# A change to a kernel

A Trainium2 kernel in raw Bass. Each change is traced through the code before it is run; then its result is given, and at the end why.

## The inputs

The reference program's inputs, by name, type and shape:

~~~text
x: float32 [16, 224, 512]
ctx_768: float32 [16, 750, 384]
L0_xattn_Wq: float32 [512, 512]
L0_xattn_bq: float32 [512]
L0_xattn_Wk: float32 [512, 384]
L0_xattn_bk: float32 [512]
L0_xattn_Wv: float32 [512, 384]
L0_xattn_bv: float32 [512]
L0_xattn_Wo: float32 [512, 512]
L0_xattn_bo: float32 [512]
L0_ffn_w1: float32 [8, 512, 256]
L0_ffn_b1: float32 [8, 256]
L0_ffn_w2: float32 [8, 256, 512]
L0_ffn_b2: float32 [8, 512]
L0_ffn_centroids: float32 [8, 512]
L0_ffn_w_route: float32 [8, 512]
~~~

## The kernel

This version passes the check below. Parts that the changes do not touch are left out, as marked.

~~~python
from contextlib import ExitStack
import concourse.bass as bass
from concourse import mybir
F32 = mybir.dt.float32
F32R = mybir.dt.float32r
ALU = mybir.AluOpType
ACT = mybir.ActivationFunctionType
AX = mybir.AxisListType
P = 128
B, NQ, D = 16, 224, 512
NKV, C = 750, 384
H, HD = 16, 32
SCALE = 1.0 / float(HD) ** 0.5
# ... lines 14 to 25 left out
RSQRT_SEED = float(0x5F3759DF)
RSQRT_STEPS = 12
SCRATCH = {}
def rsqrt(dve, done, before, src, eps, guard, v, y, tmp, first=0, last=RSQRT_STEPS):
    steps = [lambda: dve.tensor_scalar(v, src, eps, None, guard),
             lambda: dve.tensor_scalar(y.bitcast(I32), v.bitcast(I32), 1, None, ALU.logical_shift_right),
             lambda: dve.tensor_scalar(y.bitcast(I32), y.bitcast(I32), -1.0, RSQRT_SEED, ALU.mult, ALU.add)]
    for _ in range(3):
        steps += [lambda: dve.tensor_tensor(out=tmp, in0=y, in1=y, op=ALU.mult),
                  lambda: dve.scalar_tensor_tensor(out=tmp, in0=tmp, scalar=-0.5, in1=v, op0=ALU.mult, op1=ALU.mult),
                  lambda: dve.scalar_tensor_tensor(out=y, in0=tmp, scalar=1.5, in1=y, op0=ALU.add, op1=ALU.mult)]
# ... lines 37 to 51 left out
MAXIMA = ("X0", "X1", "X2")
# ... lines 53 to 58 left out
E, DE = 8, 256
# ... lines 60 to 64 left out
TILES = (2 * B * NQ + E * (P - 1)) // P
LC = TILES + 1
DUMP = B * NQ
W_PIECES = 2 * E
PE_LOW = 6
DVE_LOW = W_PIECES - PE_LOW
ACT_EARLY = E + 3
XG, YO = 6, 4
CHUNK = 8
CHUNKS = TT // CHUNK
HALF_TOKENS = B * NQ // 2
WIDE = D + 4
MASKED = -1e30
GAP_STEP = 8
C_LOADS = 4 + GH
def bank_plan():
    order = [("xT0", 0, 0), ("xT1", 0, 1), ("rw", 0, 2)]
    for g in range(-2, GROUPS + LAST):
        t, b = g % NG, g // NG
        if t == 0:
            order += [("X0", g + 1, None), ("K0", g + 2, 4), ("V4", b, 0), ("Q", g + 2, 4), ("X1", g + 1, None),
                      ("den", g - 1, 4), ("K1", g + 2, 0), ("V5", b, 1), ("Q", g + 3, 4), ("X2", g + 1, None),
# ... lines 87 to 94 stand in the diff
        elif t == 3:
            order += [("Q", g + 2, 1), ("mT", g, 2), ("V1", b + 1, 3), ("X0", g + 1, None), ("K0", g + 2, 4),
                      ("X1", g + 1, None), ("K1", g + 2, 4), ("yT0", b - 1, 1), ("yT1", b - 1, 0),
                      ("den", g - 1, 2), ("V2", b + 1, 4), ("X2", g + 1, None), ("V3", b + 1, 4),
                      ("mT", g + 1, 1)]
        if g == GROUPS - 1:
            order.append(("b1", 0, MB - 1))
    by_group = ("Q", "K0", "K1", "den", "mT") + MAXIMA
    units, ahead, used, reduced = {}, {}, [0] * MB, [0] * MB
    for kind, n, bank in order:
        if not 0 <= n < (GROUPS if kind in by_group else B):
            continue
        if kind in MAXIMA:
# ... lines 108 to 117 left out
def expert_phase(nc, x1_d, w1, b1, w2, b2, centroids, w_route, ident_d, gates_dram, out):
    x, ctxT, wqT, bq, wkT, bk, wvT, bv, woT, bo, ident, x1 = SCRATCH["attention"]
    with ExitStack() as es:
# ... lines 121 to 133 left out
        rows = nc.dram_tensor("rows_d", (2 * DUMP + YO, WIDE), F32, kind="Internal").ap()
# ... lines 135 to 167 left out
        here[0] = zone_end = max(here[0], zone_c + 4 * E * D + 2 * (2 * TT * P + TT * LC))
        bq_s, bk_s, bv_s = sb("bq_s", [P, NG]), sb("bk_s", [P, NG]), sb("bv_s", [P, NG])
        id_s = sb("id_s", [P, P])
# ... lines 171 to 181 left out
        assert here[0] <= nc.sbuf_top
        in_a, end_a = region(start)
        w1_h, w1_l = in_a("w1_h", [P, E, DC, DE], F32R), in_a("w1_l", [P, E, DC, DE], F32R)
        b1_hl, ones_r = in_a("b1_hl", [P, E, DE], F32R), in_a("ones_r", [P, P], F32R)
        b1_s, lane = in_a("b1_s", [P, 2 * E]), in_a("lane", [P, 1])
        iota, token, upper_half = in_a("iota", [P, P]), in_a("token", [P, TT]), in_a("upper_half", [P, TT])
        token16 = in_a("token16", [P, TT], F16)
        assert end_a[0] <= last_at
        table_t, table_x = in_a("table_t", [P, LC], I32), in_a("table_x", [P, LC], I32)
        which, which_i = in_a("which", [1, LC]), in_a("which_i", [1, LC], I32)
        count, tiles_f = in_a("count", [P, E], I32), in_a("tiles_f", [P, E])
        ends, bases = in_a("ends", [P, E]), in_a("bases", [P, E])
# ... lines 194 to 199 stand in the diff
        w2_l, w2_h = in_b("w2_l", [P, E, 2, D], F32R), in_b("w2_h", [P, E, 2, D], F32R)
        after_w2 = end_b[0]
        xg, y_raw = in_b("xg", [P, XG, WIDE]), in_b("y_raw", [P, 2, D])
        hid, hTs = in_b("hid", [P, 2, DE]), in_b("hTs", [P, 2, 2, 2, P], F32R)
        assert end_b[0] <= zone_c
        in_q, end_q = region(q_own_at)
        b1_th, b1_tl = in_q("b1_th", [2 * E, P], F32R), in_q("b1_tl", [2 * E, P], F32R)
        assert end_q[0] <= q_own_at + 2 * NQ * 4
        in_t, end_t = region(after_w2)
        zero, gate4 = in_t("zero", [YO, WIDE]), in_t("gate4", [P, TT, 2, 4])
        first_of_at = end_t[0]
        first_of, cand = in_t("first_of", [P, TT, E]), in_t("cand", [P, TT, E])
# ... lines 212 to 214 left out
        going = in_t("going", [P, E, 2 * TT])
        totals_at = end_t[0]
        run, prod, slot = in_t("run", [P, E, 2 * TT]), in_t("prod", [P, E, 2 * TT]), in_t("slot", [P, E, 2 * TT])
        after_totals = end_t[0]
        spot, spot_i, low_i = in_t("spot", [P, 2, TT]), in_t("spot_i", [P, 2, TT], I32), in_t("low_i", [P, 2, TT], I32)
        row16, tile16 = in_t("row16", [P, P, CHUNK], F16), in_t("tile16", [P, LC, TT], F16)
        hot_tok1 = in_t("hot_tok1", [P, LC, TT], F16)
        assert end_t[0] <= zone_c
        in_l, end_l = region(zone_c - 96)
        late_v, late_y, late_t = in_l("late_v", [P, 2, QT]), in_l("late_y", [P, 2, QT]), in_l("late_t", [P, 2, QT])
        assert end_t[0] <= zone_c - 96 and end_l[0] <= zone_c
        in_e, end_e = region(totals_at)
# ... lines 227 to 233 stand in the diff
        xTs_at = end_c[0]
        xTs = in_c("xTs", [P, 2, 2, DC, P], F32R)
        y_out = in_c("y_out", [P, YO, D])
        assert end_c[0] <= zone_end
        in_h, end_h = region(xTs_at)
        hot_row, hot_tok0 = in_h("hot_row", [P, 2 * CHUNKS, P, CHUNK], F16), in_h("hot_tok0", [P, LC, TT], F16)
        hot_tok = (hot_tok0, hot_tok1)
        in_m, end_m = region(xTs_at + 2 * CHUNKS * P * CHUNK)
        minus_one = in_m("minus_one", [P, P], F32R)
        assert end_h[0] <= zone_end
        S = es.enter_context(nc.psum_tensor("S", [P, SB, 512], F32))
        O = es.enter_context(nc.psum_tensor("O", [P, 512], F32))
# ... lines 246 to 253 left out
        x_in, res_in, x1_out, xn_out = sem("x_in"), sem("res_in"), sem("x1_out"), sem("xn_out")
# ... lines 255 to 275 left out
        made, zeroed, masks = sem("made"), sem("zeroed"), sem("masks")
        b1_hi, b1_both = sem("b1_hi"), sem("b1_both")
        gate_out, need_done, safe = sem("gate_out"), sem("need_done"), sem("safe")
# ... lines 279 to 281 left out
        route, gap_exp = sem("route"), sem("gap_exp")
        place, sums_full = sem("place"), sem("sums_full")
# ... lines 284 to 290 left out
        added = [sem(f"added{n}") for n in range(YO)]
# ... lines 292 to 308 left out
        def wait_full(eng, kind, n):
            bank, count, _ = UNITS[kind, n]
            eng.wait_ge(misc_full[bank], count + 1)
# ... lines 312 to 337 left out
        with nc.Block() as block:
            @block.sync
            def _(sp):
# ... lines 341 to 347 left out
                def load_x(b):
                    if b:
                        wait_full(sp, "xT1", b - 1)
                    sp.dma_start(x_ln[0:QP, :, :], xv[b]).then_inc(x_in, 16)
                def load_res(b):
                    if b == B - 1:
                        wait_full(sp, "xT1", b)
# ... lines 355 to 370 left out
                def store_x1(b):
# ... lines 372 to 375 left out
                    sp.dma_start(x1v[b], residual_of(b)[0:QP, :, :]).then_inc(x1_out, 16)
# ... lines 377 to 404 left out
                def stack_k_low(g):
# ... lines 406 to 409 left out
                    wait_free(sp, "K1", g)
# ... lines 411 to 425 left out
                def put_max(g):
                    if not 0 <= g < GROUPS:
                        return
                    wait_free(sp, "mT", g)
# ... lines 430 to 435 left out
                for dst, src in ((id_s[:, :], ident), (bq_s[:, :], bq), (bv_s[:, :], bv),
# ... lines 437 to 450 left out
                def before(g):
# ... lines 452 to 456 left out
                    if g == GROUPS:
                        sp.wait_ge(zeroed, 1)
# ... lines 459 to 501 left out
                wait_full(sp, "O1", B - 1)
                sp.dma_start(b2_all[:, :, :], b2.rearrange("(a e) n -> a e n", a=1).broadcast_to([P, E, D])
                             ).then_inc(b2_in, 16)
                sp.wait_ge(route, 15)
                for i in range(2):
                    sp.dma_start(gates_of[i], gate4[0:QP, :, i, :]).then_inc(gate_out, 16)
                sp.wait_ge(need_done, 1)
                for i in range(1, TILES):
                    counts = [sp.value_load(need[0:1, n, i:i + 1], min_val=16, max_val=16 * (TILES + 1)) for n in range(YO)]
                    for n in range(YO):
                        sp.wait_ge(added[n], counts[n])
                    sp.sem_inc(safe, 1)
                sp.wait_ge(x1_out, 16 * B)
                for n in range(YO):
                    sp.wait_ge(added[n], 16 * (len(range(n, TILES, YO)) + 1))
            @block.gpsimd
            def _(pool):
# ... lines 519 to 524 left out
                def add_step(g, i):
# ... lines 526 to 531 left out
                    if i == 0:
                        if g >= 2:
                            wait_full(pool, "den", g - 2)
                        pool.tensor_tensor(out=total, in0=tiles[0], in1=tiles[1], op=ALU.add).then_inc(sum_step, 1)
                    else:
                        pool.wait_ge(sum_step, 5 * g + i)
                        pool.tensor_tensor(out=total, in0=total, in1=tiles[half], op=ALU.add).then_inc(sum_step, 1)
# ... lines 539 to 542 left out
                def add_bo(b):
# ... lines 544 to 549 left out
                    for qt in range(QT):
                        x = residual_of(b)[0:QP, qt, :]
                        pool.tensor_tensor(out=x, in0=x, in1=bo_s[0:QP, :], op=ALU.add).then_inc(bo_added, 1)
                def ln_rsqrt(b):
# ... lines 554 to 559 left out
                    pool.tensor_scalar(ve[0:QP, :], mv[0:QP, :, 1], EPS, None, ALU.add).then_inc(newton, 1)
# ... lines 561 to 568 left out
                    pool.tensor_scalar(rtmp[0:QP, :], rtmp[0:QP, :], -0.5, 1.5, ALU.mult, ALU.add).then_inc(newton, 1)
# ... lines 570 to 573 left out
                def y_rsqrt(b):
# ... lines 575 to 581 left out
                    pool.tensor_scalar(v, m[:, :, 1], EPS, None, ALU.add).then_inc(newton2, 1)
# ... lines 583 to 590 left out
                    pool.tensor_scalar(tmp, tmp, -0.5, 1.5, ALU.mult, ALU.add).then_inc(newton2, 1)
# ... lines 592 to 602 left out
                    pool.tensor_scalar(sq, sq, float(D), NORM_EPS2, ALU.mult, ALU.max).then_inc(newton2, 1)
# ... lines 604 to 610 left out
                    pool.tensor_scalar(tmp, tmp, -0.5, 1.5, ALU.mult, ALU.add).then_inc(newton2, 1)
# ... lines 612 to 622 left out
                def constants():
                    wait_full(pool, "K1", GROUPS - 1)
# ... lines 625 to 631 left out
                    pool.memset(b1_hl[:, :, :].bitcast(F32), 0.0).then_inc(zeroed, 1)
                def after(g):
# ... lines 634 to 639 left out
                    wait_full(pool, "den", GROUPS - 1)
                    pool.memset(zero[:, :], 0.0).then_inc(zeroed, 1)
                    pool.memset(gate4[:, :, :, :], 0.0).then_inc(zeroed, 1)
# ... lines 643 to 650 left out
                    pool.iota(tile16[:, :, :], [[1, LC], [0, TT]], base=0, channel_multiplier=0,
# ... lines 652 to 654 left out
                    pool.tensor_tensor(out=token16[:, :], in0=token[:, :], in1=upper_half[:, :], op=ALU.add).then_inc(made, 1)
# ... lines 656 to 694 left out
                def add_rows(i):
# ... lines 696 to 698 left out
                    pool.indirect_dma_start(out=out[:, :],
                                            out_offset=bass.IndirectOffsetOnAxis(ap=table_t[:, i:i + 1], axis=0),
                                            in_=y_out[:, i % YO, :], in_offset=None, bounds_check=DUMP - 1,
                                            oob_is_err=False, compute_op=ALU.add).then_inc(added[i % YO], 16)
                pool.wait_ge(zeroed, 3)
                for n in range(YO):
                    pool.dma_start(rows[2 * DUMP + n:2 * DUMP + n + 1, :], zero[n:n + 1, :]).then_inc(added[n], 16)
                for n in range(YO):
                    pool.wait_ge(added[n], 16)
                pool.wait_ge(gate_out, 32)
                pool.wait_ge(x1_out, 16 * B)
# ... lines 710 to 718 left out
            def _(act):
                def w_split(dst, raw, scale, n):
                    act.wait_ge(w_in[n], 16)
                    act.activation(*heads_apart(dst, raw, n), ACT.Copy, scale=scale).then_inc(w_hi, 1)
                def ctx_hi_part(b, c):
                    act.wait_ge(ctx_in[c], 16 * (b + 1))
                    if b and c == 0:
                        wait_full(act, "K1", NG * b - 1)
                        wait_full(act, "V5", b - 1)
                    act.activation(ctx_h[:, c, :], ctx_r[:, c, :], ACT.Copy).then_inc(ctx_hi, 1)
# ... lines 729 to 732 left out
                def ln_apply(b):
# ... lines 734 to 736 left out
                    for qt in range(QT):
                        act.activation(x_ln[0:QP, qt, :], x_ln[0:QP, qt, :], ACT.Identity, bias=shift[0:QP, qt:qt + 1],
                                       scale=rstd[0:QP, qt:qt + 1]).then_inc(xn_done, 1)
                def xT_part(b, i):
# ... lines 741 to 745 left out
                    act.activation(xT_h[:, 2 * i:2 * i + 2, :],
                                   bank_of(f"xT{i}", b)[:, 0:2 * NQ].rearrange("p (c n) -> p c n", c=2),
                                   ACT.Copy).then_inc(xT_hi, 1)
# ... lines 749 to 767 left out
                def v_out(b, kt):
# ... lines 769 to 776 left out
                    act.activation(v01[0:KP, kt, :], bank[0:KP, 0:2 * P], ACT.Copy)
                    act.activation(v23[0:KP, b % 2, kt, :], bank[0:KP, 2 * P:4 * P],
                                   ACT.Copy).then_inc(freed(f"V{kt}", b), 1)
                def max_out(g):
                    if not 0 <= g < GROUPS:
                        return
                    wait_full(act, "mT", g)
                    if g:
                        act.wait_ge(m_in, 16 * g)
                    act.activation(mneg[:, :], bank_of("mT", g)[0:GH * QT, 0:QP], ACT.Copy, scale=-1.0).then_inc(freed("mT", g), 1)
# ... lines 787 to 797 left out
                def o_copy(g):
# ... lines 799 to 803 left out
                    act.activation(o_s[:, :], O[:, 0:NQ], ACT.Copy).then_inc(ocopy_done, 1)
                def o_hi(g):
                    if not 0 <= g < GROUPS:
                        return
                    wait_free(act, "den", g)
                    if g >= OS:
                        wait_full(act, "O1", (g - OS) // NG)
                    act.activation(oT_h[:, g % OS, :], o_s[:, :], ACT.Identity,
                                   bias=bv_s[:, g % NG:g % NG + 1]).then_inc(oh_done, 1)
                def keep_parts(b):
                    if not 0 <= b < B:
                        return
                    wait_full(act, "lgs", b)
                    if b:
                        wait_full(act, "lg", b - 1)
                    act.activation(lg_parts[:, :], bank_of("lgs", b)[:, 0:NQ], ACT.Copy).then_inc(freed("lgs", b), 1)
                def y_apply(b):
# ... lines 821 to 823 left out
                    if b < B - 1:
                        act.wait_ge(x1_out, 16 * (b + 1))
# ... lines 826 to 829 left out
                    for qt in range(QT):
                        act.activation(x_res[0:QP, qt, :], residual_of(b)[0:QP, qt, :], ACT.Identity, bias=shift2[0:QP, qt:qt + 1],
                                       scale=scales[:, qt:qt + 1]).then_inc(yn_done, 1)
                def yT_part(b, i):
# ... lines 834 to 838 left out
                    act.activation(y_T[:, 2 * i:2 * i + 2, :],
                                   bank_of(f"yT{i}", b)[:, 0:2 * NQ].rearrange("p (c n) -> p c n", c=2),
                                   ACT.Copy).then_inc(freed(f"yT{i}", b), 1)
# ... lines 842 to 851 left out
                xT_part(0, 1)
                w_split(wv_h, raw_v, 1.0, 2)
                wait_full(act, "rw", 0)
                act.activation(rw_sums[0:QP, :], bank_of("rw", 0)[0:QP, 2 * E * DC:2 * E * (DC + 1)], ACT.Copy)
                act.activation(rw[:, :, 0:2 * E], bank_of("rw", 0)[:, 0:2 * E * DC].rearrange("p (c e) -> p c e", e=2 * E),
                               ACT.Copy).then_inc(freed("rw", 0), 1)
                w_split(wo_h, raw_o, 1.0, 3)
                act.wait_ge(consts, CONSTS)
                def rest_part(k):
                    act.wait_ge(rest_full, k + 1)
                    act.activation(pieces[DVE_LOW + k][2], (HP, Y)[k % 2], ACT.Copy).then_inc(rest_out, 1)
                def w_part(n):
# ... lines 864 to 871 stand in the diff
                    if g == GROUPS:
                        act.wait_ge(kst_in[1], 48 * GH * (GROUPS // 2))
                        act.wait_ge(qst_in[1], 48 * (GROUPS // 2))
# ... lines 875 to 881 stand in the diff
                    exps(g, 0)
                    v_out(b, 4)
                    exps(g, 1)
                    q_hi(g + 2)
                    exps(g, 2)
                    exps(g, 3)
                    ln_apply(b + 1)
                    exps(g, 4)
                    o_copy(g - 1)
                    exps(g, 5)
                    k_hi(g + 2, 1)
                    v_out(b, 5)
                    exps(g, 6)
# ... lines 895 to 901 stand in the diff
                    exps(g, 10)
                    exps(g, 11)
                def second(g, b):
                    k_hi(g + 2, 0)
                    exps(g, 0)
                    exps(g, 1)
                    xT_part(b + 1, 0)
                    o_copy(g - 1)
                    exps(g, 2)
                    exps(g, 3)
                    ctx_high(b + 1)
                    k_hi(g + 2, 1)
# ... lines 914 to 941 left out
                def fourth(g, b):
# ... lines 943 to 945 left out
                    exps(g - 1, 10)
                    exps(g - 1, 11)
                    if b < B:
                        y_apply(b - 1)
                    exps(g, 0)
                    k_hi(g + 2, 0)
                    exps(g, 1)
                    exps(g, 2)
                    exps(g, 3)
                    k_hi(g + 2, 1)
                    o_copy(g - 1)
                    yT_part(b - 1, 0)
# ... lines 958 to 963 stand in the diff
                    v_out(b + 1, 2)
                    exps(g, 7)
                    exps(g, 8)
                    o_hi(g - 1)
                    exps(g, 9)
                    max_out(g + 1)
                    v_out(b + 1, 3)
                    exps(g, 10)
                    exps(g, 11)
# ... lines 973 to 980 stand in the diff
                w_part(ACT_EARLY + 2)
                act.wait_ge(route, GAP_STEP)
                act.activation(gap[0:QP, :], gap[0:QP, :], ACT.Exp).then_inc(gap_exp, 1)
                rest_part(1)
                for n in range(ACT_EARLY + 3, W_PIECES):
                    w_part(n)
                for k in range(2, PE_LOW):
                    rest_part(k)
                def x_high(i):
                    act.wait_ge(t_full, i + 1)
                    if i >= 2:
                        act.wait_ge(h_full, i - 1)
                    act.activation(xTs[:, 0, i % 2, :, :], XT[:, i % 2, :].rearrange("p (c n) -> p c n", n=P),
                                   ACT.Copy).then_inc(xh_done, 1)
# ... lines 995 to 999 left out
                def h_high(i):
# ... lines 1001 to 1003 left out
                    act.activation(hTs[:, 0, i % 2, :, :], ht(i)[:, 0:DE].rearrange("p (c n) -> p c n", n=P),
                                   ACT.Copy).then_inc(hh_done, 1)
                def y_scale(i):
                    act.wait_ge(y_read, i + 1)
                    act.wait_ge(added[i % YO], 16 * (i // YO + 1))
                    act.wait_ge(g_in[i % XG], 16 * (i // XG + 1))
                    act.activation(y_out[:, i % YO, :], y_raw[:, i % 2, :], ACT.Identity,
                                   scale=xg[:, i % XG, D:D + 1]).then_inc(y_done, 1)
# ... lines 1012 to 1024 left out
            def _(dve):
                def w_rest(dst, hi, raw, scale, n):
# ... lines 1027 to 1032 left out
                    dve.scalar_tensor_tensor(out=low, in0=source, scalar=scale, in1=hi[:, :, :],
# ... lines 1034 to 1053 left out
                def q_lo(g):
# ... lines 1055 to 1057 left out
                    dve.scalar_tensor_tensor(out=ql_s[:, g % 2, :], in0=bank_of("Q", g)[:, 0:NQ],
                                             scalar=bq_s[:, g % NG:g % NG + 1], in1=qh_s[:, g % 2, :], op0=ALU.add,
                                             op1=ALU.subtract).then_inc(freed("Q", g), 1)
                def k_lo(g, i):
# ... lines 1062 to 1065 left out
                    dve.scalar_tensor_tensor(out=kl_s[:, g % 2, off:off + w], in0=bank_of(f"K{i}", g)[:, 0:w],
                                             scalar=bk_s[:, g % NG:g % NG + 1], in1=kh_s[:, g % 2, off:off + w],
                                             op0=ALU.add, op1=ALU.subtract).then_inc(freed(f"K{i}", g), 1)
                def maximum(g, m):
# ... lines 1070 to 1075 left out
                    if u < QT:
                        dve.tensor_reduce(mx_parts[0:QP, pair, u, 0:1], M[0:QP, pair, 0:FIRST_KEYS], AX.X,
# ... lines 1078 to 1080 left out
                    dve.tensor_reduce(mx_parts[0:QP, pair, :, 1], both, AX.X, ALU.max).then_inc(max_done, 1)
                def top(g):
                    if not 0 <= g < GROUPS:
                        return
                    if g:
                        wait_full(dve, "mT", g - 1)
                    dve.wait_ge(max_done, 2 * XU * (g + 1))
                    dve.tensor_reduce(mx[0:QP, :], mx_parts[0:QP].rearrange("p j q k -> p (j q) k"), AX.X,
                                      ALU.max).then_inc(top_done, 1)
                def invert(g):
                    if not 0 <= g < GROUPS:
                        return
                    wait_full(dve, "den", g)
                    den = bank_of("den", g)[:, 0:NQ]
                    dve.reciprocal(den, den).then_inc(inverted, 1)
                def normalise(g):
# ... lines 1097 to 1100 left out
                    dve.tensor_tensor(out=o_s[:, :], in0=o_s[:, :], in1=bank_of("den", g)[:, 0:NQ],
                                      op=ALU.mult).then_inc(freed("den", g), 1)
                def o_lo(g):
# ... lines 1104 to 1106 left out
                    dve.scalar_tensor_tensor(out=oT_l[:, g % OS, :], in0=o_s[:, :], scalar=bv_s[:, g % NG:g % NG + 1],
                                             in1=oT_h[:, g % OS, :], op0=ALU.add, op1=ALU.subtract).then_inc(ol_done, 1)
                def residual(b, qt):
# ... lines 1110 to 1114 left out
                    dve.tensor_tensor(out=x, in0=bank_of(f"O{qt}", b)[0:QP, :], in1=x,
                                      op=ALU.add).then_inc(freed(f"O{qt}", b), 1)
                def late_root(b):
# ... lines 1118 to 1121 left out
                    dve.tensor_scalar(v[:, 0, :], var, EPS, None, ALU.add).then_inc(newton2, 1)
                    dve.wait_ge(newton2, n + 1)
                    dve.reciprocal(tmp[:, 0, :], v[:, 0, :]).then_inc(newton2, 1)
# ... lines 1125 to 1127 left out
                    dve.tensor_scalar(v[:, 1, :], tmp[:, 0, :], float(D), NORM_EPS2, ALU.mult, ALU.max).then_inc(newton2, 1)
# ... lines 1129 to 1151 left out
                def last_logits(qt):
# ... lines 1153 to 1162 left out
                    dve.scalar_tensor_tensor(out=kept, in0=pull[0:QP, 0:E], scalar=late_y[0:QP, 1, qt:qt + 1],
                                             in1=pull[0:QP, E:2 * E], op0=ALU.mult, op1=ALU.add
# ... lines 1165 to 1167 left out
                def keep_logits(b, qt):
# ... lines 1169 to 1179 left out
                    dve.scalar_tensor_tensor(out=kept, in0=both[:, 0:E], scalar=length[0:QP, qt:qt + 1], in1=kept,
                                             op0=ALU.mult, op1=ALU.add).then_inc(freed("lg", b) if qt else lg_copied, 1)
# ... lines 1182 to 1188 left out
                dve.tensor_reduce(pick[:, :], id_s[:, :].rearrange("p (c n) -> p n c", n=HD)[:, 0:2 * E, :], AX.X,
                                  ALU.add).then_inc(consts, 1)
                dve.wait_ge(cent_ss, 1)
                rsqrt(dve, newton_c, 0, css[:, :], NORM_EPS2, ALU.max, cve[:, :], cinv[:, :], ctmp[:, :])
                dve.tensor_scalar(rc[0:E, :], rc[0:E, :], cinv[:, 0:1], None, ALU.mult).then_inc(cent_done, 1)
                dve.wait_ge(cent_done, 1)
                dve.tensor_reduce(rw_sum[:, :], rc[:, :], AX.X, ALU.add).then_inc(cent_done, 1)
                w_rest(wq_l, wq_h, raw_q, SCALE, 1)
                xT_rest(0, 0)
                xT_rest(0, 1)
                w_rest(wv_l, wv_h, raw_v, 1.0, 2)
                w_rest(wo_l, wo_h, raw_o, 1.0, 3)
                def w_part(n):
                    src, hi, lo = pieces[n]
                    dve.wait_ge(ew_hi, n + 1)
# ... lines 1204 to 1215 stand in the diff
                                          ALU.is_le).then_inc(masks, 1)
                def first(g, b):
                    maximum(g + 1, 0)
                    maximum(g + 1, 1)
                    k_lo(g + 2, 0)
                    q_lo(g + 2)
                    maximum(g + 1, 2)
                    invert(g - 1)
                    maximum(g + 1, 3)
                    normalise(g - 1)
                    k_lo(g + 2, 1)
                    maximum(g + 1, 4)
# ... lines 1228 to 1231 left out
                    keep_logits(b - 2, 0)
                    keep_logits(b - 2, 1)
                def second(g, b):
                    maximum(g + 1, 0)
                    maximum(g + 1, 1)
                    k_lo(g + 2, 0)
                    maximum(g + 1, 2)
                    xT_rest(b + 1, 0)
                    maximum(g + 1, 3)
                    invert(g - 1)
                    k_lo(g + 2, 1)
                    normalise(g - 1)
# ... lines 1244 to 1250 stand in the diff
                    top(g + 1)
                    residual(b - 1, 1)
                def third(g, b):
                    maximum(g + 1, 0)
                    maximum(g + 1, 1)
                    k_lo(g + 2, 0)
                    maximum(g + 1, 2)
                    y_stats(b - 1)
                    k_lo(g + 2, 1)
                    o_lo(g - 2)
                    maximum(g + 1, 3)
                    q_lo(g + 2)
# ... lines 1263 to 1286 left out
                def over_e(ap):
                    return ap.unsqueeze(2).broadcast_to([QP, TT, E])
# ... lines 1289 to 1291 left out
                gp, g1, g2 = gap[0:QP, :], gate4[0:QP, :, 0, 0], gate4[0:QP, :, 1, 0]
                dve.wait_ge(made, 5)
                wait_free(dve, "lg", B - 1)
                dve.tensor_reduce(m1, lg, AX.X, ALU.max).then_inc(route, 1)
                dve.wait_ge(route, 1)
                dve.tensor_tensor(out=cd, in0=lg, in1=over_e(m1), op=ALU.is_equal).then_inc(route, 1)
                dve.wait_ge(route, 2)
                dve.tensor_tensor(out=cd, in0=cd, in1=ranks, op=ALU.mult).then_inc(route, 1)
                dve.wait_ge(route, 3)
                dve.tensor_reduce(bs, cd, AX.X, ALU.max).then_inc(route, 1)
                dve.wait_ge(route, 4)
                dve.tensor_tensor(out=p1, in0=cd, in1=over_e(bs), op=ALU.is_equal).then_inc(route, 1)
                dve.wait_ge(route, 5)
                dve.scalar_tensor_tensor(out=lg, in0=p1.bitcast(F32), scalar=MASKED, in1=lg, op0=ALU.mult,
                                         op1=ALU.add).then_inc(route, 1)
                dve.wait_ge(route, 6)
                dve.tensor_reduce(m2, lg, AX.X, ALU.max).then_inc(route, 1)
                dve.wait_ge(route, 7)
                dve.tensor_tensor(out=gp, in0=m2, in1=m1, op=ALU.subtract).then_inc(route, 1)
                dve.tensor_tensor(out=cd, in0=lg, in1=over_e(m2), op=ALU.is_equal).then_inc(route, 1)
                dve.wait_ge(route, 9)
                dve.tensor_tensor(out=cd, in0=cd, in1=ranks, op=ALU.mult).then_inc(route, 1)
                dve.wait_ge(route, 10)
# ... lines 1315 to 1334 stand in the diff
                                       0.0, ALU.mult, ALU.add).then_inc(place, 1)
                dve.wait_ge(place, 1)
                dve.tensor_scalar(count[0:QP], runs[:, :, 2 * TT - 1], float(P - 1), None, ALU.add).then_inc(place, 1)
                dve.wait_ge(place, 2)
                dve.tensor_scalar(count[0:QP], count[0:QP], 7, None, ALU.logical_shift_right).then_inc(place, 1)
                dve.wait_ge(place, 3)
                dve.tensor_copy(tiles_f[0:QP], count[0:QP]).then_inc(place, 1)
                dve.wait_ge(place, 4)
                dve.tensor_tensor_scan(ends_q, going[0:QP, 0:E, 1], tiles_f[0:QP], 0.0, ALU.mult, ALU.add).then_inc(place, 1)
                dve.wait_ge(place, 5)
                dve.tensor_tensor(out=bases_q, in0=ends_q, in1=tiles_f[0:QP], op=ALU.subtract).then_inc(place, 1)
                dve.wait_ge(place, 6)
                dve.scalar_tensor_tensor(out=prods, in0=bases_q.unsqueeze(2).broadcast_to([QP, E, 2 * TT]),
                                         scalar=float(P), in1=runs, op0=ALU.mult, op1=ALU.add).then_inc(place, 1)
# ... lines 1349 to 1354 left out
                dve.tensor_reduce(spot[0:QP].rearrange("p i t -> p (i t)"), by_k(slots), AX.X, ALU.add).then_inc(place, 1)
# ... lines 1356 to 1360 left out
                dve.tensor_scalar(spot_i[0:QP], spot_i[0:QP], 7, None, ALU.logical_shift_right).then_inc(place, 1)
# ... lines 1362 to 1365 left out
                def find_columns(i):
                    if i:
                        dve.wait_ge(col_done, 2 * i)
                    dve.tensor_tensor(out=hot_eq[0:QP], in0=tile16[0:QP],
                                      in1=high[0:QP, i, :].unsqueeze(1).broadcast_to([QP, LC, TT]),
                                      op=ALU.is_equal).then_inc(col_done, 1)
                    dve.wait_ge(col_done, 2 * i + 1)
                    dve.tensor_tensor(out=hot_tok[i][0:QP], in0=hot_eq[0:QP],
                                      in1=token16[0:QP, :].unsqueeze(1).broadcast_to([QP, LC, TT]),
                                      op=ALU.mult).then_inc(col_done, 1)
                def find_rows(i, c):
                    tt, n = slice(CHUNK * c, CHUNK * (c + 1)), CHUNKS * i + c
# ... lines 1378 to 1383 stand in the diff
                    find_columns(i)
                    if i:
# ... lines 1386 to 1391 stand in the diff
                dve.wait_ge(place, 16)
                dve.tensor_reduce(which[:, :], past[:, :, :], AX.X, ALU.add).then_inc(place, 1)
                dve.wait_ge(place, 17)
                dve.tensor_copy(which_i[:, :], which[:, :]).then_inc(which_done, 1)
                dve.tensor_tensor(out=past[:, :, :], in0=past[:, :, :],
                                  in1=tiles_f[0:1, 0:E - 1].unsqueeze(1).broadcast_to([1, LC, E - 1]),
# ... lines 1398 to 1410 stand in the diff
                dve.tensor_scalar(later[:, :], seconds, 0.0, None, ALU.not_equal).then_inc(table_step, 1)
                dve.wait_ge(table_step, 1)
                dve.tensor_tensor(out=slot_f[:, :], in0=seconds, in1=slot_f[:, :], op=ALU.add).then_inc(table_step, 1)
                dve.wait_ge(table_step, 3)
                dve.tensor_scalar(empty[:, :], slot_f[:, :], 0.0, float(DUMP - HALF_TOKENS), ALU.is_equal,
                                  ALU.mult).then_inc(table_step, 1)
                dve.tensor_scalar(above[:, :], slot_f[:, :], 0.0, None, ALU.is_gt).then_inc(table_step, 1)
                dve.wait_ge(table_step, 4)
                dve.scalar_tensor_tensor(out=slot_f[:, :], in0=slot_f[:, :], scalar=float(HALF_TOKENS), in1=empty[:, :],
                                         op0=ALU.add, op1=ALU.add).then_inc(table_step, 1)
                dve.wait_ge(table_step, 6)
                dve.tensor_tensor(out=slot_f[:, :], in0=slot_f[:, :], in1=above[:, :], op=ALU.subtract).then_inc(table_step, 1)
                dve.wait_ge(table_step, 7)
                dve.tensor_copy(table_t[:, :], slot_f[:, :]).then_inc(table_step, 1)
                dve.scalar_tensor_tensor(out=table_x[:, :], in0=slot_f[:, :], scalar=2.0, in1=later[:, :],
# ... lines 1426 to 1432 stand in the diff
                    dve.tensor_tensor(out=xTs[:, 1, i % 2, :, :], in0=XT[:, i % 2, :].rearrange("p (c n) -> p c n", n=P),
                                      in1=xTs[:, 0, i % 2, :, :], op=ALU.subtract).then_inc(xl_done, 1)
                def h_low(i):
                    dve.wait_ge(hh_done, i + 1)
                    dve.tensor_tensor(out=hTs[:, 1, i % 2, :, :],
                                      in0=ht(i)[:, 0:DE].rearrange("p (c n) -> p c n", n=P),
                                      in1=hTs[:, 0, i % 2, :, :], op=ALU.subtract).then_inc(hl_done, 1)
                def expert_of(i):
                    return dve.value_load(which_i[0:1, i:i + 1], min_val=0, max_val=E - 1)
                def y_bias(i, e):
                    dve.wait_ge(y_full, i + 1)
                    if i >= 2:
                        dve.wait_ge(y_done, i - 1)
                    dve.tensor_tensor(out=y_raw[:, i % 2, :], in0=Y[:, i % 2, :], in1=b2_all[:, e, :],
                                      op=ALU.add).then_inc(y_read, 1)
                dve.wait_ge(which_done, 1)
                x_low(0)
# ... lines 1450 to 1455 stand in the diff
                        x_low(i + 2)
                    y_bias(i, e)
                    if i + 1 < TILES:
                        e = expert_of(i + 1)
                        h_low(i + 1)
            @block.tensor
            def _(pe):
                def claim(kind, n):
                    bank, count, reduced = UNITS[kind, n]
                    if count:
                        pe.wait_ge(misc_free[bank], count)
                    if reduced:
                        pe.wait_ge(max_done, reduced)
                    return M[:, bank, :], misc_full[bank]
                def transpose_x(b, i):
# ... lines 1471 to 1474 left out
                    for c in range(2):
                        for qt in range(QT):
                            o = c * NQ + qt * QP
                            last = pe.transpose(out[:, o:o + QP], x_ln[0:QP, qt, P * (2 * i + c):P * (2 * i + c + 1)],
                                                id_s[0:QP, 0:QP])
                    last.then_inc(full, 1)
                def transpose_y(b, i):
# ... lines 1482 to 1485 left out
                    if b == B - 1:
                        source = residual_of(b)
                        wait_free(pe, "O0", b)
                        wait_free(pe, "O1", b)
                    else:
                        pe.wait_ge(yn_done, QT * (b + 1))
                    for c in range(2):
                        for qt in range(QT):
                            o = c * NQ + qt * QP
                            last = pe.transpose(out[:, o:o + QP],
                                                source[0:QP, qt, P * (2 * i + c):P * (2 * i + c + 1)],
                                                id_s[0:QP, 0:QP])
# ... lines 1498 to 1530 left out
                def project_q(g):
# ... lines 1532 to 1534 left out
                    if g % NG == 0:
                        wait_free(pe, "xT0", g // NG)
                        wait_free(pe, "xT1", g // NG)
# ... lines 1538 to 1580 left out
                def transpose_max(g):
                    if not 0 <= g < GROUPS:
                        return
                    out, full = claim("mT", g)
                    pe.wait_ge(top_done, g + 1)
                    pe.transpose(out[0:GH * QT, 0:QP], mx[0:QP, :], id_s[0:QP, 0:QP]).then_inc(full, 1)
# ... lines 1587 to 1617 left out
                def denominators(g):
                    if not 0 <= g < GROUPS:
                        return
                    out, full = claim("den", g)
# ... lines 1622 to 1654 left out
                pe.matmul(out[0:QP, 2 * E * DC:2 * E * (DC + 1)], rw_sum[:, :].broadcast_to([2 * E, QP]), id_s[0:2 * E, 0:2 * E],
                          start=True, stop=True)
                for c in range(DC):
                    last = pe.transpose(out[:, 2 * E * c:2 * E * (c + 1)], rc[:, P * c:P * (c + 1)],
                                        id_s[0:2 * E, 0:2 * E])
# ... lines 1660 to 1663 left out
                def after(g):
                    if g == GROUPS - 1:
                        pe.wait_ge(eb_in, 16)
                        out, full = claim("b1", 0)
                        pe.transpose(out[0:2 * E, 0:P], b1_s[:, :], id_s[:, :]).then_inc(full, 1)
# ... lines 1669 to 1789 left out
                def rest_part(k):
                    _, hi, lo = pieces[DVE_LOW + k]
                    banks, out = ((GH - 1, GH), HP) if k % 2 == 0 else ((0, 1), Y)
                    pe.wait_ge(ew_hi, DVE_LOW + k + 1)
# ... lines 1794 to 1798 left out
                    for h in range(2):
                        pe.matmul(out[:, h, :], id_s[:, :], lo[:, h, :].bitcast(F32), start=True, stop=False)
                        last = pe.matmul(out[:, h, :], minus_one[:, :], hi[:, h, :], start=False, stop=True)
                    last.then_inc(rest_full, 1)
                pe.wait_ge(masks, 2)
                for k in range(2):
                    rest_part(k)
                pe.wait_ge(route, 12)
# ... lines 1807 to 1811 left out
                for i in range(2):
                    pe.wait_ge(col_done, 2 * (i + 1))
                    for c in range(CHUNKS):
                        pe.wait_ge(row_done, CHUNKS * i + c + 1)
                        for k in range(CHUNK * c, CHUNK * (c + 1)):
                            last = pe.matmul(ht(i)[:, 0:LC], hot_row[0:QP, CHUNKS * i + c, :, k % CHUNK],
                                             hot_tok[i][0:QP, :, k], start=k == 0, stop=k == TT - 1)
                        last.then_inc(hot_used, 1)
                def fold_x(i):
# ... lines 1821 to 1824 left out
                    for c in range(DC):
                        last = pe.transpose(XT[:, i % 2, P * c:P * (c + 1)], xg[:, i % XG, P * c:P * (c + 1)], id_s[:, :])
# ... lines 1827 to 1838 left out
                def fold_h(i):
# ... lines 1840 to 1842 left out
                    for j in range(2):
                        last = pe.transpose(ht(i)[:, P * j:P * (j + 1)], hid[:, i % 2, P * j:P * (j + 1)], id_s[:, :])
# ... lines 1845 to 1867 left out
                pe.wait_ge(ew_lo, DVE_LOW)
# ... lines 1869 to 1914 left out
~~~

## The check

Each version is built for the chip and then run in the instruction-level simulator with its race detector on. The run must end, and the outputs must be finite and agree with the reference within bounds. A version can fail by a data race, a semaphore race, a deadlock, NaN or inf, wrong values, a read of memory that it has not written, or a refusal by the build. The simulator fills memory that was never written with NaN and refuses most reads of bytes that still belong to an earlier tile. The race detector takes semaphore waits and drains, with what follows from them, as order. Queue order serves between TensorE's matmuls and transposes, except in the row-tile case below; on another engine it does not order a compute instruction's write after an earlier compute instruction's read, whatever the distance. It also counts as data races, when nothing orders them, two engines on one PSUM bank and 32-partition quadrant, reads included; two matmuls from different row tiles of one tiling mode into one bank and quadrant; and two Pool instructions in which different Q7 cores both read or both write the same 16 partitions, the cores being counted from each operand's start partition. A wait on an engine's compute instruction covers its earlier compute instructions. Most reads of SBUF or PSUM bytes last written under another tensor's name are refused, padding included.

## Change 1, to the kernel above

~~~diff
--- before.py
+++ after.py
@@ -87,8 +87,8 @@
                       ("lgs", b - 2, 1), ("mT", g + 1, 3), ("lg", b - 2, 4)]
         elif t == 1:
             order += [("X0", g + 1, None), ("K0", g + 2, 4), ("X1", g + 1, None), ("xT0", b + 1, 4),
-                      ("K1", g + 2, 1), ("den", g - 1, 0), ("O0", b - 1, 4), ("X2", g + 1, None),
-                      ("O1", b - 1, 4), ("xT1", b + 1, 0), ("mT", g + 1, 2), ("X0", g + 2, None)]
+                      ("K1", g + 2, 1), ("den", g - 1, 0), ("O0", b - 1, 4 if b < B else 0), ("X2", g + 1, None),
+                      ("O1", b - 1, 4 if b < B else 2), ("xT1", b + 1, 0), ("mT", g + 1, 2), ("X0", g + 2, None)]
         elif t == 2:
             order += [("K0", g + 2, 4), ("X1", g + 1, None), ("K1", g + 2, 4), ("Q", g + 2, 0), ("V0", b + 1, 4),
                       ("X2", g + 1, None), ("den", g - 1, 4)]
@@ -194,6 +194,7 @@
         need = in_a("need", [1, YO, LC], I32)
         low, high = in_a("low", [P, 2, TT], F16), in_a("high", [P, 2, TT], F16)
         above = in_a("above", [P, LC])
+        landed = in_a("landed", [1, LC])
         empty, slot_f, later = in_a("empty", [P, LC]), in_a("slot_f", [P, LC]), in_a("later", [P, LC])
         assert end_a[0] <= zone_b
         in_b, end_b = region(zone_b)
@@ -227,7 +228,7 @@
         hot_eq = in_e("hot_eq", [P, LC, TT], F16)
         assert end_e[0] <= after_totals
         in_p, end_p = region(first_of_at)
-        past, landed = in_p("past", [1, LC, E - 1]), in_p("landed", [1, LC])
+        past = in_p("past", [1, LC, E - 1])
         assert end_p[0] <= most_at
         in_c, end_c = region(zone_c)
         b2_all = in_c("b2_all", [P, E, D])
@@ -864,8 +865,13 @@
                     src, hi, lo = pieces[n]
                     act.wait_ge(ew_in[n], 16)
                     act.activation(hi, lo.bitcast(F32), ACT.Copy).then_inc(ew_hi, 1)
+                def negate_identity():
+                    wait_full(act, "O1", B - 1)
+                    act.activation(minus_one[:, :], id_s[:, :], ACT.Copy, scale=-1.0).then_inc(masks, 1)
                 def after(g):
                     if g == GROUPS - 1:
+                        for n in range(3):
+                            w_part(n)
                         wait_full(act, "b1", 0)
                         act.wait_ge(x_full, XU * GROUPS)
                         act.activation(b1_th[:, :], bank_of("b1", 0)[0:2 * E, 0:P], ACT.Copy).then_inc(b1_hi, 1)
@@ -875,7 +881,7 @@
                         act.wait_ge(pv_done, 3 * GROUPS)
                         wait_full(act, "den", GROUPS - 1)
                         act.wait_ge(b1_both, 32)
-                        for n in range(ACT_EARLY):
+                        for n in range(3, ACT_EARLY):
                             w_part(n)
                 def first(g, b):
                     k_hi(g + 2, 0)
@@ -895,7 +901,8 @@
                     exps(g, 7)
                     o_hi(g - 1)
                     q_hi(g + 3)
-                    keep_parts(b - 2)
+                    if b - 2 < B - 1:
+                        keep_parts(b - 2)
                     max_out(g + 1)
                     exps(g, 8)
                     exps(g, 9)
@@ -958,6 +965,8 @@
                     exps(g, 4)
                     yT_part(b - 1, 1)
                     if b == B:
+                        negate_identity()
+                        keep_parts(b - 1)
                         y_apply(b - 1)
                     exps(g, 5)
                     exps(g, 6)
@@ -973,8 +982,6 @@
                 for g in range(-2, GROUPS + LAST):
                     (first, second, third, fourth)[g % NG](g, g // NG)
                     after(g)
-                wait_full(act, "O1", B - 1)
-                act.activation(minus_one[:, :], id_s[:, :], ACT.Copy, scale=-1.0).then_inc(masks, 1)
                 for n in range(ACT_EARLY, ACT_EARLY + 2):
                     w_part(n)
                 rest_part(0)
@@ -1204,12 +1211,13 @@
                     dve.tensor_tensor(out=lo, in0=lo.bitcast(F32), in1=hi, op=ALU.subtract).then_inc(ew_lo, 1)
                 def after(g):
                     if g == GROUPS - 1:
+                        w_part(0)
+                        w_part(1)
                         dve.wait_ge(b1_hi, 1)
                         dve.tensor_tensor(out=b1_tl[:, :], in0=bank_of("b1", 0)[0:2 * E, 0:P], in1=b1_th[:, :],
                                           op=ALU.subtract).then_inc(freed("b1", 0), 1)
                     if g == GROUPS:
-                        for n in range(4):
-                            w_part(n)
+                        w_part(2)
                     if g == GROUPS + 2:
                         dve.wait_ge(made, 8)
                         dve.tensor_scalar(behind[:, :], iota[:, :], float(DUMP + 1), lane[:, 0:1], ALU.add,
@@ -1244,7 +1252,7 @@
                     residual(b - 1, 0)
                     if b == B:
                         y_stats_half(B - 1, 0)
-                        w_part(4)
+                        w_part(3)
                     maximum(g + 1, 4)
                     maximum(g + 1, 5)
                     xT_rest(b + 1, 1)
@@ -1315,20 +1323,13 @@
                 dve.tensor_reduce(bs, cd, AX.X, ALU.max).then_inc(route, 1)
                 dve.wait_ge(route, 11)
                 dve.tensor_tensor(out=p2, in0=cd, in1=over_e(bs), op=ALU.is_equal).then_inc(route, 1)
-                dve.wait_ge(gap_exp, 1)
-                dve.wait_ge(zeroed, 3)
-                dve.wait_ge(x1_out, 16 * B)
-                dve.tensor_scalar(g1, gp, 1.0, None, ALU.add).then_inc(route, 1)
-                dve.wait_ge(route, 13)
-                dve.reciprocal(g1, g1).then_inc(route, 1)
-                dve.wait_ge(route, 14)
-                dve.tensor_tensor(out=g2, in0=gp, in1=g1, op=ALU.mult).then_inc(route, 1)
                 def by_k(ap):
                     return ap.rearrange("p e k -> p k e")
                 sums = XT[0:QP, 1, 0:2 * TT * E]
                 behinds = XT[0:QP, 0, 0:2 * TT * E].rearrange("p (e k) -> p e k", e=E)
                 ends_q, bases_q = ends[0:QP], bases[0:QP]
                 runs, prods, slots = run[0:QP], prod[0:QP], slot[0:QP]
+                dve.wait_ge(x1_out, 16 * B)
                 dve.wait_ge(sums_full, 1)
                 dve.wait_ge(made, 8)
                 dve.tensor_tensor_scan(runs.rearrange("p e k -> p (e k)"), going[0:QP].rearrange("p e k -> p (e k)"), sums,
@@ -1378,6 +1379,14 @@
                     dve.tensor_tensor(out=hot_row[0:QP, n], in0=row16[0:QP],
                                       in1=low[0:QP, i, tt].unsqueeze(1).broadcast_to([QP, P, CHUNK]),
                                       op=ALU.is_equal).then_inc(row_done, 1)
+                def find_gates():
+                    dve.wait_ge(gap_exp, 1)
+                    dve.wait_ge(zeroed, 3)
+                    dve.tensor_scalar(g1, gp, 1.0, None, ALU.add).then_inc(route, 1)
+                    dve.wait_ge(route, 13)
+                    dve.reciprocal(g1, g1).then_inc(route, 1)
+                    dve.wait_ge(route, 14)
+                    dve.tensor_tensor(out=g2, in0=gp, in1=g1, op=ALU.mult).then_inc(route, 1)
                 dve.wait_ge(made, 12)
                 dve.wait_ge(xn_out, 32 * B)
                 for i in range(2):
@@ -1386,6 +1395,8 @@
                         dve.wait_ge(rest_full, PE_LOW)
                     for c in range(CHUNKS):
                         find_rows(i, c)
+                    if i == 0:
+                        find_gates()
                 dve.tensor_tensor(out=past[:, :, :], in0=iota[0:1, 0:LC].unsqueeze(2).broadcast_to([1, LC, E - 1]),
                                   in1=ends[0:1, 0:E - 1].unsqueeze(1).broadcast_to([1, LC, E - 1]),
                                   op=ALU.is_ge).then_inc(place, 1)
@@ -1398,13 +1409,6 @@
                                   op=ALU.mult).then_inc(place, 1)
                 dve.wait_ge(place, 18)
                 dve.tensor_reduce(landed[:, :], past[:, :, :], AX.X, ALU.add).then_inc(place, 1)
-                dve.wait_ge(place, 19)
-                for n in range(YO):
-                    dve.tensor_scalar(need[:, n, :], landed[:, :], float(YO - 1 - n), None, ALU.add).then_inc(place, 1)
-                dve.wait_ge(place, 19 + YO)
-                dve.tensor_scalar(need[:, :, :], need[:, :, :], 2, None, ALU.logical_shift_right).then_inc(place, 1)
-                dve.wait_ge(place, 20 + YO)
-                dve.tensor_scalar(need[:, :, :], need[:, :, :], 16.0, 16.0, ALU.mult, ALU.add).then_inc(need_done, 1)
                 dve.wait_ge(hot_used, 2 * CHUNKS)
                 firsts, seconds = ht(0)[:, 0:LC], ht(1)[:, 0:LC]
                 dve.tensor_copy(slot_f[:, :], firsts).then_inc(table_step, 1)
@@ -1426,7 +1430,7 @@
                                          op0=ALU.mult, op1=ALU.add).then_inc(table_step, 1)
                 dve.wait_ge(table_step, 9)
                 dve.tensor_copy(settled[:, :], ones[:, 0:1]).then_inc(table_done, 1)
-                for n in range(5, DVE_LOW):
+                for n in range(4, DVE_LOW):
                     w_part(n)
                 def x_low(i):
                     dve.wait_ge(xh_done, i + 1)
@@ -1450,6 +1454,13 @@
                 e = expert_of(0)
                 x_low(1)
                 h_low(0)
+                dve.wait_ge(place, 19)
+                for n in range(YO):
+                    dve.tensor_scalar(need[:, n, :], landed[:, :], float(YO - 1 - n), None, ALU.add).then_inc(place, 1)
+                dve.wait_ge(place, 19 + YO)
+                dve.tensor_scalar(need[:, :, :], need[:, :, :], 2, None, ALU.logical_shift_right).then_inc(place, 1)
+                dve.wait_ge(place, 20 + YO)
+                dve.tensor_scalar(need[:, :, :], need[:, :, :], 16.0, 16.0, ALU.mult, ALU.add).then_inc(need_done, 1)
                 dve.wait_ge(b2_in, 16)
                 for i in range(TILES):
                     if i + 2 < TILES:
~~~

### Trace

1. Hunks in order.
 - Bank plan, t == 1: `O0`/`O1` of batch B-1 go to banks 0 and 2 instead of 4.
 - `landed` (256 bytes on one row) moves from `in_p` to `in_a`, in two hunks.
 - ACT: `negate_identity` is defined (`minus_one`, `masks`); pieces 0..2 move to `after(GROUPS-1)`; `after(GROUPS)` does 3..10.
 - ACT: `keep_parts(B-1)` and `negate_identity` move into `fourth` with b == B; the old `minus_one` write is removed.
 - DVE: pieces 0, 1 at GROUPS-1, 2 at GROUPS, 3 in `second`, 4..9 after the tables.
 - DVE: the gate arithmetic becomes `find_gates`, between the two `find_columns` trips; `x1_out` stays before the scan.
 - DVE: the `need` arithmetic moves after `h_low(0)`.

2. Banks. `b < B else 0` differs only at g = GROUPS+1, b = B. Can another unit hold bank 0 or 2 there? At that step `xT1` n = 17, `mT`, `K1` and `den` GROUPS are out of range and skipped. Later, bank 0 has `yT1` of B-1 and bank 1 has `yT0` then `lgs`. Counts come from `UNITS`, so `claim`, `wait_full` and `freed` follow the plan. Bank 0 is released by DVE (`residual`) and then by ACT (`yT_part`). ACT's release waits for a transpose, and `transpose_y` for B-1 has `wait_free(pe, "O0", b)` and O1 as well. The increments are ordered.

3. With one shared bank 4, O1 full implied `residual(B-1, 0)` done; now it does not. Does anybody lean on that? O1 full guards the `b2_all` load and `minus_one`, both in zone_c. The residual touches `residual_of(b)` and its PSUM bank. `residual_of(B-1)` is still read later, by `transpose_y` and `y_apply`, so it cannot be what the b2 load was allowed to overwrite. Earlier DVE work on the attention path is covered because the O matmuls consume `oT_l`, the result of `o_lo`. Closed as far as printed.

4. Expert-phase reuse of banks 0 and 2. PE does `pe.wait_ge(masks, 2)`, needing one increment from ACT and one from DVE at GROUPS+2. The DVE one is after `residual(b - 1, 1)` of `second(GROUPS+1, B)`. Both residual reads therefore precede those PE writes.

5. `minus_one`. It starts 2·4·128·8 = 8192 bytes into the `xTs` zone, the second half of the 16384-byte `hot_row`. DVE writes that half in trip i = 1, after `rest_full` reaches `PE_LOW`, when PE has finished reading it. The early write still has `wait_full(act, "O1", B - 1)`. O1 is issued at GROUPS+1 and ACT asks at GROUPS+3, so this wait can be met. `id_s` is loaded at the start.

6. `keep_parts(B-1)` now precedes `y_apply(B-1)`. Does `lgs` depend on `y_apply`? For b == B-1 `transpose_y` takes `source = residual_of(b)` and waits for O0 and O1, not `yn_done`. Both `yT_part` calls precede the new line, so `y_T` is written and banks 1 and 0 are released. `lg` B-2 belongs to g = GROUPS, so its wait is met. The call in `first` is skipped by `if b - 2 < B - 1`, so there is one call per batch. No cycle appears.

7. Moving `masks` ahead of `y_apply` removes an order. The retained `x1_out` wait before the scan hints that `run` may overlay a residual buffer which ACT reads in `y_apply(B-1)`. The removed `gap_exp` wait used to order that read. Is anything left? The scan waits `sums_full`, which PE gives after `rest_part(0)` and `rest_part(1)`. Those need `ew_hi` 11 and 12. `w_part(10)` is in `after(GROUPS)`, too early to help. `w_part(11)` follows the whole group loop, hence `y_apply`. ACT's increment 12 reaches DVE through PE, and a wait on an engine's compute instruction covers its earlier compute instructions. Closed by `pe.wait_ge(ew_hi, DVE_LOW + k + 1)` with k = 1.

8. The removed `zeroed` wait before the scan: DVE has `made` 5 before routing and `made` 8 here, from Pool instructions after the memsets. `find_gates` itself keeps `zeroed` 3 before writing `gate4`.

9. `find_gates` uses `gp`. ACT's Exp waits `route` 8, and the subtraction is the eighth increment (six, then `m2` seven, then `gp` eight). Route 12 is `p2`; 13, 14 and 15 follow. SP waits 15 and stores, and Pool waits `gate_out` 32 before the gathers that reuse those bytes. ACT's path to Exp needs `rest_part(0)` and `ew_in` only, not DVE tables. `past` is bounded by `most_at` and is written after `find_gates`. Can trip i = 1 block on `rest_full` 6? PE and ACT feed it with no printed need for a later DVE step.

10. `need`. The fourth `place` step of that tail is `landed`, count 19; the four `need` writes give 23 and the shift 24, matching 19+YO and 20+YO. `landed` is now read after gathers refill `xg`, which shares bytes with `in_p`; its new home in `in_a` is outside `in_b`. `past` is last read by the landed reduction, ahead of `table_done` on DVE. The growth is 256 bytes against an assert whose total cannot be formed.

11. Could the later `need_done` lock? DVE reaches it after `h_low(0)`, needing gathers 0 and 1 only. `add_rows(0)` needs `y_scale(0)`, after `y_bias(0)`, after `need`. SP's `safe` is for i >= 1. No printed gather of tiles 0 or 1 waits on `safe`; the Pool loop itself is left out.

12. Early pieces 0..2 on ACT. The old place had waits `kst_in`, `qst_in`, `pv_done`, `den` and `b1_both`; the new place has `ew_in[n]` only. Two questions arise.
 - Bytes: a w1 piece is 4·256·4 = 4 KiB, so if pieces run by expert, 0..2 cover the first 12 KiB of `w1_h` at `start`. The attention tensors there are left out. ACT has by then waited for the last K, Q and V units in `k_hi`, `q_hi` and `v_out`, so projection reads are over; the probability buffer would not be covered.
 - Liveness: does SP load pieces 0..2 before anything needing `b1_hi`? The loads are left out. SP's printed GROUPS wait is `zeroed` 1, which Pool meets after the last K1.
 Neither gives a visible failure.

13. DVE counts. `w_part(0)` and `(1)` need `ew_hi` 1 and 2, and ACT gives them before its b1 copy; DVE's b1 subtraction follows. `w_part(2)` needs 3, given at GROUPS-1. `w_part(3)` needs 4, after ACT's `b1_both` wait, which rests on DVE's b1 subtraction already issued. Pieces 4..9 complete `ew_lo` to 10 = `DVE_LOW`. No cycle.

14. Weighing. The riskiest new access is ACT's write of pieces 0..2 without `pv_done` and the stack waits, with `act.wait_ge(ew_in[n], 16)` as its only printed direct guard. The most delicate dropped order, `y_apply` before the scan, is held by `ew_hi` 12 through `sums_full`. The moves of `landed`, the gates and `need` are consistent in place and count. No fault follows from the printed lines; the forecast is a pass, with a race under the early pieces as the remaining risk.

Verdict before the run: it passes the check (chance of passing: 69 in 100).

### Result

The version passed the check. It also gave the right result on a Trainium2 chip.

## Why change 1 passed

A near version failed with a data race:

~~~text
RaceCondition: Single-core race (core 0)
READ(past_173) without proper synchronization with prior op WRITE(xg_142) that updates g_in2 to 16, but this READ only waited on g_in2 >= 0. The prior op is SDMA packets on SWDGE queue 0 (qPoolDynamic) engines 0,1,2,3,4,5,6,7,8,9,10,11,12,13,14,15 (#6 on engine 0).
Prior Instruction I-6939 :  PL DMACopy out=[dt.float32@xg_142_set+1032:[[3096, 128], [1, 516]]] in=[dt.float32@rows_d_set:[[516, 7172], [1, 516]], dt.int32@table_x_126_set+2:[[64, 128], [1, 1]], R[Pool_last_index_6937]] queue=qPoolDynamic mode=Copy oob_is_err=True cce_op=AluOpType.bypass single_packet=False ant_dge_precooked=False  update:S[g_in2]+=16
[cut]
~~~

From that version to this one:

~~~diff
--- before.py
+++ after.py
@@ -195,4 +195,5 @@
         low, high = in_a("low", [P, 2, TT], F16), in_a("high", [P, 2, TT], F16)
         above = in_a("above", [P, LC])
+        landed = in_a("landed", [1, LC])
         empty, slot_f, later = in_a("empty", [P, LC]), in_a("slot_f", [P, LC]), in_a("later", [P, LC])
         assert end_a[0] <= zone_b
@@ -228,5 +229,5 @@
         assert end_e[0] <= after_totals
         in_p, end_p = region(first_of_at)
-        past, landed = in_p("past", [1, LC, E - 1]), in_p("landed", [1, LC])
+        past = in_p("past", [1, LC, E - 1])
         assert end_p[0] <= most_at
         in_c, end_c = region(zone_c)
@@ -1404,4 +1405,9 @@
                 dve.wait_ge(place, 17)
                 dve.tensor_copy(which_i[:, :], which[:, :]).then_inc(which_done, 1)
+                dve.tensor_tensor(out=past[:, :, :], in0=past[:, :, :],
+                                  in1=tiles_f[0:1, 0:E - 1].unsqueeze(1).broadcast_to([1, LC, E - 1]),
+                                  op=ALU.mult).then_inc(place, 1)
+                dve.wait_ge(place, 18)
+                dve.tensor_reduce(landed[:, :], past[:, :, :], AX.X, ALU.add).then_inc(place, 1)
                 dve.wait_ge(hot_used, 2 * CHUNKS)
                 firsts, seconds = ht(0)[:, 0:LC], ht(1)[:, 0:LC]
@@ -1449,9 +1455,4 @@
                 x_low(1)
                 h_low(0)
-                dve.tensor_tensor(out=past[:, :, :], in0=past[:, :, :],
-                                  in1=tiles_f[0:1, 0:E - 1].unsqueeze(1).broadcast_to([1, LC, E - 1]),
-                                  op=ALU.mult).then_inc(place, 1)
-                dve.wait_ge(place, 18)
-                dve.tensor_reduce(landed[:, :], past[:, :, :], AX.X, ALU.add).then_inc(place, 1)
                 dve.wait_ge(place, 19)
                 for n in range(YO):
~~~

The riskiest move is `need`, now computed after `h_low(0)`, when gathers are refilling `xg`.

From the code, `xg` and `zero` both start at `after_w2`. `zero` takes 516·4 = 2064 bytes and `gate4` 32·2·4·4 = 1024. So, with `zero` padded to 2080, `past` starts 3104 bytes in and, at 64·7·4 = 1792 bytes, ends at 4896. Slot 2 of `xg` covers 4128 to 6192, so it overlaps the tail of `past`. It would also cover a `landed` placed right after `past`.

Two things keep this right. `landed` now lies in `in_a`, which ends by `zone_b`. The multiply and reduction that read `past` stay ahead of `table_done` on DVE, and the gathers read `table_x`, which is finished before it. Pool's wait on `table_done` is not printed.

The near version ran those two instructions after `h_low(0)`. Its message names a `past_173` read against I-6939 writing `xg_142` at +1032 = 2·516, slot 2, with `g_in2` waited only to 0. `x_low(0)` and `x_low(1)` cover slots 0 and 1 only. The reading instruction is cut; it is likely the multiply or the reduction.

The deciding rule is the check's: only waits and drains, with what follows from them, order a DMA write against a DVE read.

The trace in hindsight. The forecast was right. Step 10 decided it: `past` is last read ahead of `table_done`, and `landed` has left the bytes that `xg` reuses. It gave no byte offsets; the near run's slot 2 agrees with them. Step 9's placement of `past` after `find_gates` also holds.



Step 12 left open the early ACT pieces without `pv_done`; the run settles that they raise no race or deadlock in the check, while their overlay and loads stay unprinted. Step 7 rested on the left-out lines that raise `sums_full`, and step 11 on the unprinted Pool loop.

To carry over. When work is moved past the point where gathers start refilling a buffer, lay out in bytes every tensor the moved instructions still read. Then check each overlapped slot against the semaphores already waited on, since waits for slots 0 and 1 do not cover slot 2.
